# A change to a kernel

A Trainium2 kernel in raw Bass. Each change is traced through the code before it is run; then its result is given, and at the end why.

## The inputs

The reference program's inputs, by name, type and shape:

~~~text
x: float32 [12500, 32]
src: int32 [400000]
dst: int32 [400000]
edge_attr_3: float32 [400000, 3]
edge_attr_32: float32 [400000, 32]
edge_attr_4: float32 [400000, 4]
edge_attr_5: float32 [400000, 5]
edge_attr_8: float32 [400000, 8]
edge_weight1: float32 [400000, 1]
L0_gnn_W1: float32 [32, 64]
L0_gnn_b1: float32 [64]
L0_gnn_W2: float32 [64, 256]
L0_gnn_b2: float32 [256]
L0_gnn_si_w0: float32 [8, 8]
L0_gnn_si_w1: float32 [8, 8]
L1_gnn_W: float32 [6, 8, 8]
L2_gnn_W1: float32 [32, 64]
L2_gnn_b1: float32 [64]
L2_gnn_W2: float32 [64, 32]
L2_gnn_b2: float32 [32]
L3_gnn_W1: float32 [8, 64]
L3_gnn_b1: float32 [64]
L3_gnn_W2: float32 [64, 64]
L3_gnn_b2: float32 [64]
L3_gnn_W3: float32 [64, 256]
L3_gnn_b3: float32 [256]
L3_gnn_Ws: float32 [8, 8]
L3_gnn_Wv: float32 [8, 8]
~~~

## The kernel

This version passes the check below. Parts that the changes do not touch are left out, as marked.

~~~python
from contextlib import ExitStack
import concourse.bass as bass
import numpy as np
from concourse import mybir
F32 = mybir.dt.float32
I32 = mybir.dt.int32
U32 = mybir.dt.uint32
BF16 = mybir.dt.bfloat16
ALU = mybir.AluOpType
ACT = mybir.ActivationFunctionType
AX = mybir.AxisListType.X
DVE_ONLY = [mybir.EngineType.DVE]
NODES, EDGES, FEAT, MUL = 12500, 400000, 32, 8
P = 128
TILES = 5
BLOCK = TILES * P
SLOTS = 4
REAL_BLOCKS = EDGES // BLOCK
TURNS = -(-REAL_BLOCKS // SLOTS)
# ... lines 20 to 26 stand in the diff
SUPER = REAL_BLOCKS // SUPERS
STILES = SUPER * TILES
COVERED = 124
BY_CELL = COVERED * SUPER
ROWS_UNTIL = 12
BY_ROW = ROWS_UNTIL // 2
ROW_SLOTS = 2
FOUR = 4
CAP = 64
WIDTHS = ((28, 56), (56, 108), (84, 152), (COVERED, 216))
DSTS = WIDTHS[-1][1]
BINS = 100
PARTS = 3
SAME = 4
QUAD = 4
CELL_TILES = BINS * CAP // P
# ... lines 43 to 51 left out
HID = 64
WPATHS = 4 * MUL * MUL
HARM = 9
OUTER = 4 * FEAT + 5 * 3 * MUL
OCH = 125
NT = 125
NODE_TILES = NODES // NT
# ... lines 59 to 63 left out
V_V = 3 * MUL * MUL // 2
MSG = MUL + V_V + 3 * MUL
LO_SPLIT = REAL_BLOCKS // 125
def edge_order(a, fill=0):
    a = np.concatenate([a, np.full((BLOCKS * BLOCK - EDGES,) + a.shape[1:], fill, a.dtype)])
    a = a.reshape((BLOCKS, TILES, P) + a.shape[1:])
    a = np.moveaxis(a, 1, 2)
    return np.ascontiguousarray(np.concatenate([a, a[:SLOTS]]))
def edge_major(a):
    a = np.concatenate([a, np.zeros((BLOCKS * BLOCK - EDGES, a.shape[1]), a.dtype)])
    a = np.moveaxis(a.reshape(BLOCKS, BLOCK, -1), 1, 2)
# ... lines 75 to 86 left out
def message_sums():
    m = np.zeros((MSG, FEAT), np.float32)
# ... lines 89 to 150 left out
def build(nc, a, out):
    with ExitStack() as ctx:
# ... lines 153 to 156 left out
        lo_row = dram("lowest_target", [1, BLOCKS], F32)
# ... lines 158 to 161 left out
        k = {
            "nc": nc,
            "local": sb("local", [P, BLOCKS, TILES]),
            "iota0": sb("iota0", [P, WINDOW]),
            "lo": sb("lo", [1, BLOCKS]),
# ... lines 167 to 188 left out
        with ExitStack() as conv:
            held = lambda name, shape, dt: conv.enter_context(nc.sbuf_tensor(name, shape, dt))
            k["rest"] = held("rest", [P, BLOCKS, TILES], F32)
# ... lines 192 to 205 left out
def setup(nc, a, k, lo_row, span_row, self_w, self_scale):
    with ExitStack() as ctx:
        sb = lambda name, shape, dt=F32: ctx.enter_context(nc.sbuf_tensor(name, shape, dt))
        sem = lambda name: ctx.enter_context(nc.semaphore(name))
        by_block = sb("by_block", [125, LO_SPLIT, BLOCK], I32)
        by_block_f = sb("by_block_f", [125, LO_SPLIT, BLOCK])
        by_lane = sb("by_lane", [P, BLOCKS * TILES], I32)
# ... lines 213 to 216 left out
        none = sb("none", [1, BLOCKS - REAL_BLOCKS])
        lo_all = sb("lo_all", [P, BLOCKS])
# ... lines 219 to 229 left out
        with nc.Block() as block:
            @block.sync
            def _(sp):
                sp.dma_start(by_block[:, :, :], a["dst"].rearrange("(p b e) -> p b e", b=LO_SPLIT, e=BLOCK))\
# ... lines 234 to 242 left out
                sp.dma_start(lo_row[0:1, 0:REAL_BLOCKS].rearrange("o (p b) -> (o p) b", b=LO_SPLIT), lowest[:, :])\
                  .then_inc(lo_stored, 16)
                sp.dma_start(lo_row[0:1, REAL_BLOCKS:BLOCKS], none[:, :]).then_inc(lo_stored, 16)
# ... lines 246 to 248 left out
                sp.dma_start(lo_all[:, :], lo_row.broadcast_to([P, BLOCKS])).then_inc(lo_loaded, 16)
# ... lines 250 to 252 left out
            def _(pool):
# ... lines 254 to 257 left out
                pool.iota(k["iota0"][:, :], pattern=[[1, WINDOW]], base=0, channel_multiplier=0,
# ... lines 259 to 276 left out
            def _(act):
                for g, ps in enumerate(own_ps):
                    first, last = g * QUAD * QUAD, min((g + 1) * QUAD * QUAD, NODE_TILES)
                    act.wait_ge(own_mixed, g + 1)
                    nc.scalar.activation(k["u"][0:NT, first:last, :].rearrange("p j f -> p (j f)"),
                                         ps[:, 0:(last - first) * FEAT], ACT.Copy).then_inc(own_copied, 1)
                act.wait_ge(own_copied, len(own_ps))
            @block.vector
            def _(dve):
# ... lines 286 to 306 left out
                dve.tensor_tensor(k["local"][:, :, :], k["local"][:, :, :],
                                  lo_all[:, :, None].broadcast_to([P, BLOCKS, TILES]), ALU.subtract)\
# ... lines 309 to 313 left out
                by_super = lo_all[:, 0:REAL_BLOCKS].rearrange("p (s b) -> p s b", b=SUPER)
# ... lines 315 to 326 left out
def hold(engine, sem, value, passed):
    engine.wait_ge(sem, value)
    engine.sem_inc(passed, 1)
class Turns:
    def __init__(self, engine, k):
        self.engine = engine
        self.passes = engine.value_load(k["passes"][0:1, 0:1], min_val=0, max_val=NODES) // WINDOW + 1
    def flat(self):
        return self.engine.Fori(0, self.passes * TURNS, 1)
def load_blocks(sp, k, loads, used, loaded, ended):
    def fill(slot, block):
        for dst, src in loads:
            sp.dma_start(dst[slot], src(block)).then_inc(loaded[slot], 16)
# ... lines 340 to 342 left out
    with sp.Fori(0, turns.passes, 1) as p:
        with sp.Fori(0, TURNS, 1) as i:
            for s in range(SLOTS):
                sp.wait_ge(used, (p * TURNS + i) * SLOTS + s + 1)
                fill(s, i * SLOTS + (SLOTS + s))
    for s in range(SLOTS):
        hold(sp, loaded[s], (turns.passes * TURNS + 1) * (16 * len(loads)), ended)
# ... lines 350 to 358 left out
class Windows:
    def __init__(self, dve, k, iota, base_f, base, stepped, parts, lead=1, blocks=BLOCKS):
        self.dve, self.k, self.iota, self.base_f, self.base, self.stepped = dve, k, iota, base_f, base, stepped
        self.lead = lead
        if parts is None:
            dve.sem_inc(stepped, 1)
        else:
            dve.memset(k["acc"][0:parts[0], 0:parts[1], :], 0.0).then_inc(stepped, 1)
        dve.tensor_copy(iota[:, :], k["iota0"][:, :]).then_inc(stepped, 1)
        dve.memset(base_f[:, :], float(NODES)).then_inc(stepped, 1)
        dve.wait_ge(stepped, 3)
        dve.tensor_copy(base_f[:, lead:lead + blocks], k["lo"][:, 0:blocks]).then_inc(stepped, 1)
        dve.wait_ge(stepped, 4)
        dve.tensor_copy(base[:, :], base_f[:, :]).then_inc(stepped, 1)
        dve.wait_ge(stepped, 5)
    def next_window(self, p):
        dve = self.dve
        dve.tensor_scalar(self.iota[:, :], self.iota[:, :], float(WINDOW), None, ALU.add).then_inc(self.stepped, 1)
        dve.tensor_scalar(self.base_f[:, :], self.base_f[:, :], float(WINDOW), float(NODES), ALU.add, ALU.min)\
           .then_inc(self.stepped, 1)
        dve.wait_ge(self.stepped, p * 3 + 7)
        dve.tensor_copy(self.base[:, :], self.base_f[:, :]).then_inc(self.stepped, 1)
        dve.wait_ge(self.stepped, p * 3 + 8)
    def bases(self, at, count=SLOTS):
        return nc_values(self.k["nc"], self.base[0:1, bass.ds(at, count)])
    def one_hot(self, dst, block, local="local"):
        return self.dve.tensor_tensor(
            dst[:, :, :], self.iota[:, None, :].broadcast_to([P, TILES, WINDOW]),
            self.k[local][:, bass.ds(block, 1), :].rearrange("p b t -> p (b t)")[:, :, None]
            .broadcast_to([P, TILES, WINDOW]), ALU.is_equal)
def nc_values(nc, row):
    return nc.values_load_multi_w_load_instructions(row, engines=DVE_ONLY, min_val=0, max_val=NODES)[1]
def weighted_edges(nc, a, k, name, table, feats, fan_in, weights, biases, func):
    deep = len(weights) == 3
    halves = 2 if deep else 1
    fan_rows = halves * fan_in
    with ExitStack() as ctx:
        sb = lambda n, shape, dt=F32: ctx.enter_context(nc.sbuf_tensor(f"{name}_{n}", shape, dt))
        sem = lambda n: ctx.enter_context(nc.semaphore(f"{name}_{n}"))
        ring = lambda n, shape, dt=F32: [sb(f"{n}{s}", shape, dt) for s in range(SLOTS)]
        psum = lambda n, shape: ctx.enter_context(nc.psum_tensor(f"{name}_{n}_ps", shape, F32))
        idx, feat, sh = ring("idx", [P, TILES], I32), ring("feat", [fan_rows, BLOCK // halves]), ring("sh", [P, TILES, 4])
        rows, onehot, prod = ring("rows", [P, TILES, FEAT]), ring("onehot", [P, TILES, WINDOW]), ring("prod", [P, TILES, MSG])
        hidden = ring("hidden", [P, BLOCK])
        first = sb("first", [P, HALF])
        w_in, w_mid, w_out = sb("w_in", [fan_rows, halves * HID]), sb("w_mid", [P, 2, HID]), sb("w_out", [P, WPATHS])
        b_in, b_mid = sb("b_in", [halves * HID, 1]), sb("b_mid", [HID, 1])
        iota = sb("iota", [P, WINDOW])
        base_f, base = sb("base_f", [1, BEHIND + BLOCKS]), sb("base", [1, BEHIND + BLOCKS], I32)
        vsh = sb("vsh", [P, TILES, MUL, 3])
        scaled_pair = [sb(f"scaled{s}", [P, TILES, MUL + FEAT]) for s in range(2)]
        to_s = sb("to_s", [P, TILES, MUL, 2 * MUL])
        s_v = sb("s_v", [P, TILES, MUL, MUL])
        v_v = sb("v_v", [P, TILES, 3 * MUL, MUL])
        sums = sb("sums", [P, TILES, MUL])
        banks = [psum("weights0", [P, 3 * 512]), psum("weights1", [P, 3 * 512])]
        hid_ps = psum("hid", [P, 512])
        win_ps = psum("win", [P, 512])
        loaded, gathered = [sem(f"loaded{s}") for s in range(SLOTS)], [sem(f"gathered{s}") for s in range(SLOTS)]
        fed = [sem(f"fed{s}") for s in range(SLOTS)]
        params, ones = sem("params"), sem("ones")
        pre_ready, hidden_ready = sem("pre_ready"), sem("hidden_ready")
        w_ready, w_used = sem("w_ready"), sem("w_used")
        vec, summed, msg_ready, rows_scaled = sem("vec"), sem("summed"), sem("msg_ready"), sem("rows_scaled")
        spread, stepped = sem("spread"), sem("stepped")
        started, ended, held, zeroed = sem("started"), sem("ended"), sem("held"), sem("zeroed")
        PARAMS = 16 * (4 if not deep else 9)
        PER_BLOCK = 3 if deep else 2
        LAST_FEED = 1 if deep else 2
        EARLY = 3
        VEC = 5
        ZEROED = SLOTS + 3
        with nc.Block() as block:
            @block.sync
            def _(sp):
                sp.wait_ge(ones, ZEROED)
                for h in range(halves):
                    sp.dma_start(w_in[h * fan_in:(h + 1) * fan_in, h * HID:(h + 1) * HID], a[weights[0]]).then_inc(params, 16)
                    sp.dma_start(b_in[h * HID:(h + 1) * HID, :], a[biases[0]].rearrange("(h o) -> h o", o=1))\
                      .then_inc(params, 16)
                if deep:
                    for h in range(2):
                        sp.dma_start(w_mid[h * HID:(h + 1) * HID, h, :], a[weights[1]]).then_inc(params, 16)
                    sp.dma_start(b_mid[:, :], a[biases[1]].rearrange("(h o) -> h o", o=1)).then_inc(params, 16)
                sp.dma_start(w_out[0:HID, :], a[weights[-1]]).then_inc(params, 16)
                sp.dma_start(w_out[HID:HID + 1, :], a[biases[-1]].rearrange("(o n) -> o n", o=1)).then_inc(params, 16)
# ... lines 445 to 454 left out
                for s in range(EARLY):
                    sp.wait_ge(pre_ready, s * PER_BLOCK + LAST_FEED)
                    feed(s, 0 * SLOTS + (SLOTS + s))
                with sp.Fori(0, turns.passes, 1) as p:
                    with sp.Fori(0, TURNS - 1, 1) as i:
                        for s in range(SLOTS):
                            n = (p * TURNS + i) * SLOTS + s
                            sp.wait_ge(pre_ready, (n + EARLY) * PER_BLOCK + LAST_FEED)
                            feed((s + EARLY) % SLOTS, i * SLOTS + (SLOTS + s + EARLY))
                            sp.wait_ge(msg_ready, n + 1)
                            fill(s, i * SLOTS + (SLOTS + s))
                    for s in range(SLOTS):
                        n = (p * TURNS + (TURNS - 1)) * SLOTS + s
                        sp.wait_ge(pre_ready, (n + EARLY) * PER_BLOCK + LAST_FEED)
                        feed((s + EARLY) % SLOTS, 0 * SLOTS + (s + EARLY))
                        sp.wait_ge(msg_ready, n + 1)
                        fill(s, 0 * SLOTS + s)
                for s in range(SLOTS):
                    hold(sp, loaded[s], (turns.passes * TURNS + 1) * 32, ended)
                    hold(sp, fed[s], (turns.passes * TURNS + (1 + (s < EARLY))) * 16, ended)
# ... lines 475 to 477 left out
            @block.tensor
            def _(pe):
                def hidden_mm(b, slot, u):
                    if isinstance(b, int) and b * PER_BLOCK + u == 0:
                        pe.wait_ge(params, PARAMS)
                    else:
                        hold(pe, hidden_ready, b * PER_BLOCK + u, held)
                    if deep and u > 0:
                        mm = pe.matmul(hid_ps[0:HID, 0:HALF], w_mid[:, u - 1, :], first[:, :], start=True, stop=True)
                    else:
# ... lines 488 to 533 stand in the diff
                    for u in range(PER_BLOCK):
                        act.wait_ge(pre_ready, b * PER_BLOCK + u + 1)
                        if deep and u == 0:
                            step = nc.scalar.activation(first[:, :], hid_ps[:, 0:HALF], func, bias=b_in[:, 0:1])
                        else:
                            half = u - 1 if deep else u
                            step = nc.scalar.activation(
                                hidden[slot][0:HID, half * HALF:(half + 1) * HALF], hid_ps[0:HID, 0:HALF], func,
                                bias=(b_mid if deep else b_in)[:, 0:1])
# ... lines 543 to 553 stand in the diff
                    dve.memset(hidden[s][HID:, :], 0.0).then_inc(ones, 1)
                dve.memset(w_out[HID:, :], 0.0).then_inc(ones, 1)
                dve.memset(w_in[:, :], 0.0).then_inc(ones, 1)
                dve.memset(w_mid[:, :, :], 0.0).then_inc(ones, 1)
                dve.wait_ge(ones, ZEROED)
                for s in range(SLOTS):
                    dve.memset(hidden[s][HID:HID + 1, :], 1.0).then_inc(ones, 1)
                dve.wait_ge(params, PARAMS)
                dots = w_out[0:HID + 1, 0:2 * MUL * MUL].rearrange("h (o q i) -> h o q i", q=2, i=MUL)[:, :, 0, :]
                dve.tensor_scalar(dots, dots, float(1 / np.sqrt(3.0)), None, ALU.mult).then_inc(ones, 1)
# ... lines 564 to 577 stand in the diff
                        for s in range(SLOTS):
                            n = g * SLOTS + s
                            x, h, scaled = rows[s], sh[s], scaled_pair[s % 2]
                            harm = h[:, :, 1:4][:, :, None, :].broadcast_to([P, TILES, MUL, 3])
                            vecs = x[:, :, MUL:].rearrange("p t (i m) -> p t i m", m=3)
                            win.one_hot(onehot[s], i * SLOTS + s).then_inc(vec, 1)
                            dve.wait_ge(gathered[s], g * (16 * TILES) + 16 * TILES)
                            dve.wait_ge(loaded[s], g * 32 + 32)
                            dve.tensor_tensor(vsh[:, :, :, :], vecs, harm, ALU.mult).then_inc(vec, 1)
                            dve.tensor_tensor(scaled[:, :, MUL:], x[:, :, :],
                                              h[:, :, 0:1].broadcast_to([P, TILES, FEAT]), ALU.mult)\
                               .then_inc(rows_scaled, 1)
                            dve.wait_ge(w_ready, n + 1)
                            w = banks[s % 2][:, 0:TILES * WPATHS].rearrange("p (t n) -> p t n", t=TILES)
                            w_s = w[:, :, 0:2 * MUL * MUL].rearrange("p t (o i) -> p t o i", o=MUL)
                            w_sv = w[:, :, 2 * MUL * MUL:3 * MUL * MUL].rearrange("p t (o i) -> p t o i", o=MUL)
                            w_vv = w[:, :, 3 * MUL * MUL:].rearrange("p t (o i) -> p t o i", o=MUL)
                            dve.tensor_tensor(s_v[:, :, :, :], w_sv,
                                              x[:, :, None, 0:MUL].broadcast_to([P, TILES, MUL, MUL]), ALU.mult)
                            dve.wait_ge(vec, n * VEC + 2)
                            dve.tensor_reduce(scaled[:, :, 0:MUL], vsh[:, :, :, :], AX, ALU.add).then_inc(vec, 1)
                            dve.wait_ge(rows_scaled, n + 1)
                            for m in range(3):
                                v_m = scaled[:, :, 2 * MUL:].rearrange("p t (i m) -> p t m i", m=3)[:, :, m]
                                last = dve.tensor_tensor(
                                    v_v[:, :, m * MUL:(m + 1) * MUL, :], w_vv,
                                    v_m[:, :, None, :].broadcast_to([P, TILES, MUL, MUL]), ALU.mult)
                            last.then_inc(vec, 1)
                            dve.wait_ge(vec, n * VEC + 3)
                            dve.tensor_tensor(to_s[:, :, :, :], w_s,
                                              scaled[:, :, None, 0:2 * MUL].broadcast_to([P, TILES, MUL, 2 * MUL]),
                                              ALU.mult).then_inc(w_used, 1)
                            if s == 0:
                                bases = win.bases(i * SLOTS)
                            dve.wait_ge(w_used, n + 3)
                            dve.tensor_reduce(sums[:, :, :], s_v[:, :, :, :], AX, ALU.add).then_inc(vec, 1)
                            dve.tensor_reduce(prod[s][:, :, 0:MUL], to_s[:, :, :, :], AX, ALU.add)
# ... lines 615 to 628 stand in the diff
def coupled_edges(nc, a, k, table, cells, targets):
    with ExitStack() as ctx:
        sb = lambda n, shape, dt=F32: ctx.enter_context(nc.sbuf_tensor(f"coupled_{n}", shape, dt))
        sems = []
        sem = lambda n: sems.append(nc.alloc_semaphore(f"coupled_{n}")) or sems[-1]
        ring = lambda n, shape, dt=F32: [sb(f"{n}{s}", shape, dt) for s in range(DEEP)]
        bank = lambda n: ctx.enter_context(nc.psum_tensor(f"coupled_{n}", [P, 512], F32))
        idx, sh = ring("idx", [P, TILES], I32), ring("sh", [P, TILES, HARM])
        rows, onehot = ring("rows", [P, TILES, FEAT]), ring("onehot", [P, TILES, WINDOW])
        prod = ring("prod", [P, TILES, 2 * OCH])
        numbers_ps, place_ps = bank("numbers"), bank("place")
        iota, bin_of, rank = numbers_ps[:, 0:WINDOW], numbers_ps[:, P:P + STILES], numbers_ps[:, 2 * P:2 * P + STILES]
        BANK_OF = (0, 1, 0, 1, 2)
        harm_banks, win_banks = [bank(f"harm{b}") for b in range(3)], [bank(f"win{b}") for b in range(3)]
        harm = [harm_banks[b][:, 0:TILES * HARM] for b in BANK_OF]
        win_ps = [win_banks[b] for b in BANK_OF]
        base_f, base = sb("base_f", [1, LAG + REAL_BLOCKS]), sb("base", [1, LAG + REAL_BLOCKS], I32)
        loaded, gathered = [sem(f"loaded{s}") for s in range(DEEP)], [sem(f"gathered{s}") for s in range(DEEP)]
        msg_ready, spread, summed, stepped, ones = sem("msg_ready"), sem("spread"), sem("summed"), sem("stepped"), sem("ones")
        started, ended, harm_ready = sem("started"), sem("ended"), sem("harm_ready")
        ONES = 2 * DEEP + 3
        AT, LATER = STILES * BINS, STILES * (BINS + 2 * CAP)
# ... lines 651 to 653 left out
        at = spare[:, AT:LATER].rearrange("p (t c r) -> p t c r", c=2, r=CAP)
# ... lines 655 to 658 left out
        earlier, same_bin = sb("earlier", [P, P], BF16), sb("same_bin", [BINS, BINS], BF16)
        src_i = sb("src_i", [P, STILES], I32)
        src_f, src_row, src1 = (sb(n, [P, STILES]) for n in ("src_f", "src_row", "src1"))
        same, ahead, before, far = (sb(n, [P, STILES]) for n in ("same", "ahead", "before", "far"))
        dst1 = sb("dst1", [P, SUPER, TILES])
        cell, dst = sb("cell", [BINS, 2, CAP], BF16), sb("dst", [P, CELL_TILES, SAME], BF16)
# ... lines 665 to 672 left out
        with nc.Block() as block:
            @block.sync
            def _(sp):
# ... lines 676 to 685 left out
                def store_dst(i, turn):
                    sp.wait_ge(dst_copied, turn + 2)
                    sp.dma_start(targets[bass.ds(i, 1)].rearrange("o p c -> (o p) c"),
                                 dst[:, :, :].rearrange("p t c -> p (t c)")).then_inc(dst_stored, 16)
                def round_of(g, i, following):
                    n = g * DEEP + DEEP
                    sp.wait_ge(msg_ready, n + 1)
                    fill(0, following * DEEP)
                    sp.wait_ge(msg_ready, n + 2)
# ... lines 695 to 698 left out
                    sp.wait_ge(msg_ready, n + 3)
                    fill(2, following * DEEP + 2)
                    store_dst(i, g)
                    for s in range(3, DEEP):
                        sp.wait_ge(msg_ready, n + (s + 1))
# ... lines 704 to 733 left out
            def _(pe):
                def scatter(g, s):
                    pe.wait_ge(msg_ready, g * DEEP + (s + 1 + DEEP))
                    for c in range(2):
                        for t in range(TILES):
                            mm = pe.matmul(win_ps[s][0:OCH, c * WINDOW:(c + 1) * WINDOW],
                                           prod[s][:, t, c * OCH:(c + 1) * OCH], onehot[s][:, t, :],
                                           start=(t == 0), stop=(t == TILES - 1))
                    mm.then_inc(spread, 1)
                def place(g):
                    pe.wait_ge(at_ready, g + 1)
                    pe.wait_ge(copied, g + 1)
                    for t in range(STILES):
                        mm = pe.matmul(cell_ps, in_bin[:, t, :], at[:, t, :, :].rearrange("p c r -> p (c r)"),
# ... lines 748 to 764 left out
                pe.sem_inc(spread, LAG)
                pe.sem_inc(turned, 1)
                pe.wait_ge(ones, ONES)
# ... lines 768 to 779 left out
            def _(act):
                def harmonics(g, s):
                    act.wait_ge(loaded[s], g * 32 + 32)
                    act.wait_ge(msg_ready, g * DEEP + s + (DEEP + 1 - BEFORE[s]))
# ... lines 784 to 791 left out
                def copy_dst(g):
                    act.wait_ge(turned, g + 2)
                    act.wait_ge(dst_stored, g * 16 + 16)
                    nc.scalar.activation(dst[:, :, :], dst_ps[:, :, None].broadcast_to([P, CELL_TILES, SAME]), ACT.Copy)\
                      .then_inc(dst_copied, 1)
                def numbers_at_rank(g):
                    act.wait_ge(rank_ready, g + 1)
                    dst1_flat = dst1[:, :, :].rearrange("p b t -> p (b t)")
                    for t in range(STILES):
                        nc.scalar.activation(at[:, t, 0, :], at_rank[:, t, :], ACT.Copy, scale=src1[:, t:t + 1])
                        last = nc.scalar.activation(at[:, t, 1, :], at_rank[:, t, :], ACT.Copy,
                                                    scale=dst1_flat[:, t:t + 1])
                    last.then_inc(at_ready, 1)
                passes = Turns(act, k).passes
                act.sem_inc(msg_ready, DEEP)
                act.sem_inc(copied, 1)
                act.sem_inc(dst_copied, 1)
                act.sem_inc(cell_stored, 16)
                act.sem_inc(dst_stored, 16)
                act.wait_ge(set_up, 1)
                act.sem_inc(at_ready, 1)
# ... lines 813 to 825 left out
            def _(dve):
                for s in range(DEEP):
                    dve.memset(prod[s][:, :, OUTER:OUTER + 1], 1.0).then_inc(ones, 1)
                    dve.memset(prod[s][:, :, OUTER + 1:], 0.0).then_inc(ones, 1)
                for some in win_banks:
                    dve.memset(some[:, 0:2 * WINDOW], 0.0).then_inc(ones, 1)
# ... lines 832 to 837 left out
                win = Windows(dve, k, iota, base_f, base, stepped, (P, 2), LAG, REAL_BLOCKS)
                dve.wait_ge(ones, ONES)
                dve.wait_ge(step, ONCE)
                dve.sem_inc(set_up, 1)
                dve.sem_inc(summed, 1)
                passes = Turns(dve, k).passes
                def add_window(spread_to, adds, s, at):
                    dve.wait_ge(spread, spread_to)
                    dve.wait_ge(summed, adds + 1)
                    dst = k["acc"][0:OCH, :, bass.ds(at, WINDOW)]
                    dve.tensor_tensor(dst, dst, win_ps[s][0:OCH, 0:2 * WINDOW].rearrange("p (c w) -> p c w", c=2),
                                      ALU.add).then_inc(summed, 1)
# ... lines 850 to 876 left out
                def ranks_of_super(g, i):
                    base = g * STEPS + ONCE
                    tiles = [P, STILES, CAP]
# ... lines 880 to 895 left out
                    dve.tensor_tensor(at_rank[:, :, :], k["from0"][:, None, 0:CAP].broadcast_to(tiles),
                                      rank[:, :, None].broadcast_to(tiles), ALU.is_equal).then_inc(rank_ready, 1)
                    dve.tensor_scalar(k["covered"][:, bass.ds(i, 1), :].rearrange("p o t -> p (o t)"), rank[:, :],
                                      float(CAP), -GONE, ALU.is_lt, ALU.mult).then_inc(step, 1)
                with dve.Fori(0, passes, 1) as p:
                    with dve.Fori(0, ROUNDS, 1) as i:
                        g = p * ROUNDS + i
                        for s in range(DEEP):
                            n = g * DEEP + s
                            x, h = rows[s], harm[s].rearrange("p (t c) -> p t c", t=TILES)
                            if s == 0:
                                bases = win.bases(i * DEEP, DEEP)
                            win.one_hot(onehot[s], i * DEEP + s)
                            add_window(n + 1, n + p * LAG, (s - LAG) % DEEP, bases[s])
                            dve.wait_ge(gathered[s], g * (16 * TILES) + 16 * TILES)
                            dve.wait_ge(harm_ready, n + 1)
                            dve.tensor_tensor(
                                prod[s][:, :, 0:4 * FEAT].rearrange("p t (c f) -> p t c f", c=4),
                                h[:, :, 0:4][:, :, :, None].broadcast_to([P, TILES, 4, FEAT]),
                                x[:, :, None, :].broadcast_to([P, TILES, 4, FEAT]), ALU.mult)
                            dve.tensor_tensor(
                                prod[s][:, :, 4 * FEAT:OUTER].rearrange("p t (c f) -> p t c f", c=5),
                                h[:, :, 4:9][:, :, :, None].broadcast_to([P, TILES, 5, 3 * MUL]),
                                x[:, :, None, MUL:].broadcast_to([P, TILES, 5, 3 * MUL]), ALU.mult)\
                                .then_inc(msg_ready, 1)
# ... lines 921 to 924 left out
                    last = win.bases(REAL_BLOCKS, LAG)
                    for j in range(LAG):
                        add_window((p + 1) * REAL_BLOCKS + j + 1, (p + 1) * REAL_BLOCKS + p * LAG + j,
                                   (j - LAG) % DEEP, last[j])
                    win.next_window(p)
        nc.clear_and_free_semaphores(sems)
        nc.all_engine_barrier()
class Rest:
    def __init__(self, engine, k):
        self.passes = engine.value_load(k["rest_passes"][0:1, 0:1], min_val=0, max_val=NODES) // WINDOW + 1
        self.turns = engine.value_load(k["rest_turns"][0:1, 0:1], min_val=1, max_val=TURNS)
def count_rest(nc, k, missed_row):
    with ExitStack() as ctx:
        sb = lambda n, shape, dt=F32: ctx.enter_context(nc.sbuf_tensor(f"missed_{n}", shape, dt))
        sems = []
        sem = lambda n: sems.append(nc.alloc_semaphore(f"missed_{n}")) or sems[-1]
        flags = sb("flags", [P, REAL_BLOCKS, TILES])
# ... lines 942 to 944 left out
        with nc.Block() as block:
# ... lines 946 to 953 left out
            def _(dve):
                dve.tensor_copy(k["rest"][:, REAL_BLOCKS:, :], k["local"][:, REAL_BLOCKS:, :]).then_inc(step, 1)
                dve.tensor_scalar(widest_f[:, :], k["passes"][:, :], 0.0, None, ALU.add).then_inc(step, 1)
                dve.tensor_scalar(flags[:, BY_CELL:, :], k["local"][:, BY_CELL:REAL_BLOCKS, :], float(WINDOW), -GONE,
# ... lines 958 to 962 left out
                dve.tensor_tensor(k["rest"][:, BY_CELL:REAL_BLOCKS, :], k["local"][:, BY_CELL:REAL_BLOCKS, :],
                                  flags[:, BY_CELL:, :], ALU.add).then_inc(step, 1)
                dve.wait_ge(step, 5)
                dve.tensor_scalar(flags[:, :, :], k["rest"][:, 0:REAL_BLOCKS, :], -GONE / 2, None, ALU.is_gt)\
# ... lines 967 to 974 left out
                dve.tensor_scalar(turns_f[:, :], total[:, :], float(TURNS - 1), 1.0, ALU.mult, ALU.add).then_inc(step, 1)
# ... lines 976 to 1004 left out
def cell_sweep(nc, a, k, name, cells, targets, table):
    with ExitStack() as ctx:
        sb = lambda n, shape, dt=F32: ctx.enter_context(nc.sbuf_tensor(f"{name}_{n}", shape, dt))
        sems = []
        sem = lambda n: sems.append(nc.alloc_semaphore(f"{name}_{n}")) or sems[-1]
        psum = lambda n, shape: ctx.enter_context(nc.psum_tensor(f"{name}_{n}_ps", shape, F32))
# ... lines 1011 to 1017 left out
        rows_ps = [psum(f"rows{b}", [P, 512]) for b in range(PACKS // 2)]
        sum_ps = pair(psum, "sum", [P, 512])
        src_loaded = [sem(f"src_loaded{h}") for h in range(2)]
        params, zeroed, numbered = sem("params"), sem("zeroed"), pair(lambda n, _: sem(n), "numbered", None)
        current = pair(lambda n, shape: sb(n, shape, BF16), "current", [P, HALF_TILES, SAME])
        row_ready, dst_ready = sem("row_ready"), sem("dst_ready")
        gathered, copied, spread, summed = sem("gathered"), sem("copied"), sem("spread"), sem("summed")
        HALF_PACKS = PACKS // 2
        idx = sb("idx", [P, BY_ROW, TILES], I32)
        onehot = pair(sb, "onehot", [P, TILES, WINDOW])
        fetched = [sb(f"fetched{q}", [P, TILES, FEAT]) for q in range(ROW_SLOTS)]
        win_ps = psum("win", [P, 512])
# ... lines 1030 to 1032 left out
        REAL_ROW = REAL_BLOCKS - BY_CELL
# ... lines 1034 to 1043 left out
        with nc.Block() as block:
# ... lines 1045 to 1080 left out
            def _(pe):
# ... lines 1082 to 1092 left out
                def scatter(n, g, width):
                    h, b = g // HALF_PACKS, g % HALF_PACKS
                    if g % HALF_PACKS == 0:
                        pe.wait_ge(dst_ready, n * 2 + h + 1)
                        pe.wait_ge(summed, n * 2 + h + 1)
# ... lines 1098 to 1102 left out
                    mm.then_inc(spread, 1)
                def spread_rows(i, q):
# ... lines 1105 to 1107 left out
                    for t in range(TILES):
                        mm = pe.matmul(win_ps[0:FEAT, 0:WINDOW], fetched[q][:, t, :], onehot[q][:, t, :],
                                       start=(t == 0), stop=(t == TILES - 1))
                    mm.then_inc(win_spread, 1)
                def supers(i, width, with_rows, last):
                    for s in range(FOUR):
                        n = i * FOUR + s
                        for g in range(PACKS):
                            if not (last and s == FOUR - 1 and g + AHEAD >= PACKS):
# ... lines 1117 to 1120 left out
                pe.sem_inc(gathered, PACKS)
                pe.sem_inc(spread, PACKS)
                pe.wait_ge(zeroed, 1 + PACKS // 2)
# ... lines 1124 to 1127 left out
            def _(act):
                act.sem_inc(copied, HALF_PACKS)
                with act.Fori(0, COVERED, 1) as n:
                    for g in range(PACKS):
                        b = g % HALF_PACKS
                        act.wait_ge(gathered, n * PACKS + g + 1 + PACKS)
                        act.wait_ge(spread, n * PACKS + g + 1 + HALF_PACKS)
# ... lines 1135 to 1138 left out
            def _(dve):
                dve.memset(idx[:, REAL_ROW:, :], 0).then_inc(padded, 1)
                dve.memset(k["acc"][:, 0, :], 0.0).then_inc(zeroed, 1)
                for b in range(PACKS // 2):
                    dve.memset(rows[b][:, :, wide:], 0.0).then_inc(zeroed, 1)
                dve.sem_inc(summed, 2)
                dve.wait_ge(zeroed, 1 + PACKS // 2)
                def half(n, h, width):
# ... lines 1147 to 1150 left out
                    dve.wait_ge(spread, n * PACKS + (h + 1) * HALF_PACKS)
# ... lines 1152 to 1157 left out
                def add(n, h, at, width):
                    dve.wait_ge(spread, n * PACKS + (h + 1) * HALF_PACKS + PACKS)
                    dve.wait_ge(summed, n * 2 + h + 2)
                    dst = k["acc"][:, 0, bass.ds(at, width)]
                    dve.tensor_tensor(dst, dst, sum_ps[h][0:PARTS * FEAT, 0:width], ALU.add).then_inc(summed, 1)
                def one_hot(j, q):
                    rows = k["local"][:, bass.ds(j + BY_CELL, 1), :].rearrange("p b t -> p (b t)")
                    wide_hot = [P, TILES, WINDOW]
                    dve.tensor_tensor(onehot[q][:, :, :], k["iota0"][:, None, :].broadcast_to(wide_hot),
                                      rows[:, :, None].broadcast_to(wide_hot), ALU.is_equal).then_inc(hot, 1)
                def add_rows(n, j, at):
                    dve.wait_ge(win_spread, j + 1)
                    dve.wait_ge(summed, n * 2 + 4)
                    dst = k["acc"][0:FEAT, 0, bass.ds(at, WINDOW)]
                    dve.tensor_tensor(dst, dst, win_ps[0:FEAT, 0:WINDOW], ALU.add).then_inc(win_added, 1)
                def super_of(n, width, next_width, j=None, q=0, rows_before=BY_ROW):
                    row = j is not None
                    if row:
                        one_hot(j, q)
                    half(n, 1, width)
                    at = nc_values(nc, k["add_at"][0:1, bass.ds(n, 1), 0:1 + row].rearrange("o n c -> o (n c)"))
                    dve.wait_ge(win_added, rows_before + 1)
                    add(n, 0, at[0], width)
                    if next_width is not None:
                        half(n + 1, 0, next_width)
                    add(n, 1, at[0], width)
                    if row:
                        add_rows(n, j, at[1])
# ... lines 1186 to 1196 left out
                dve.sem_inc(win_added, 1)
                half(0, 0, WIDTHS[0][1])
                for part, (first, until, width) in enumerate(segments()):
                    last = WIDTHS[part + 1][1] if until < COVERED else None
# ... lines 1201 to 1204 left out
                    supers(until // FOUR - 1, width, until <= ROWS_UNTIL, last)
        nc.clear_and_free_semaphores(sems)
        nc.all_engine_barrier()
def conv_edges(nc, a, k, name, table):
    with ExitStack() as ctx:
        sb = lambda n, shape, dt=F32: ctx.enter_context(nc.sbuf_tensor(f"{name}_{n}", shape, dt))
        sem = lambda n: ctx.enter_context(nc.semaphore(f"{name}_{n}"))
        ring = lambda n, shape, dt=F32: [sb(f"{n}{s}", shape, dt) for s in range(SLOTS)]
        idx = ring("idx", [P, TILES], I32)
        rows, onehot = ring("rows", [P, TILES, FEAT]), ring("onehot", [P, TILES, WINDOW])
        iota, base_f, base = sb("iota", [P, WINDOW]), sb("base_f", [1, BLOCKS + SLOTS]), sb("base", [1, BLOCKS + SLOTS], I32)
        win_ps = [ctx.enter_context(nc.psum_tensor(f"{name}_win{b}", [P, 512], F32)) for b in range(2)]
        loaded, gathered = [sem(f"loaded{s}") for s in range(SLOTS)], [sem(f"gathered{s}") for s in range(SLOTS)]
        msg_ready, spread, summed, stepped = sem("msg_ready"), sem("spread"), sem("summed"), sem("stepped")
        started, ended = sem("started"), sem("ended")
        with nc.Block() as block:
            @block.sync
            def _(sp):
# ... lines 1223 to 1227 left out
                with sp.Fori(0, rest.passes, 1) as p:
                    with sp.Fori(0, rest.turns, 1) as i:
                        for s in range(SLOTS):
                            sp.wait_ge(spread, (p * TURNS + i) * SLOTS + s + 1)
                            fill(s, i * SLOTS + (SLOTS + s))
                for s in range(SLOTS):
                    hold(sp, loaded[s], (rest.passes - 1) * (16 * TURNS) + (rest.turns + 1) * 16, ended)
            @block.gpsimd
            def _(pool):
                rest = Rest(pool, k)
                with pool.Fori(0, rest.passes, 1) as p:
                    with pool.Fori(0, rest.turns, 1) as i:
                        for s in range(SLOTS):
                            hold(pool, loaded[s], (p * TURNS + i + 1) * 16, started)
# ... lines 1242 to 1247 left out
            def _(pe):
                rest = Rest(pe, k)
                with pe.Fori(0, rest.passes, 1) as p:
                    with pe.Fori(0, rest.turns, 1) as i:
                        g = p * TURNS + i
                        for s in range(SLOTS):
                            n = g * SLOTS + s
                            if s == 0:
                                pe.wait_ge(summed, n + 1)
                            else:
                                pe.wait_ge(summed, n)
                            pe.wait_ge(msg_ready, n + 1)
                            pe.wait_ge(gathered[s], g * (16 * TILES) + 16 * TILES)
                            for t in range(TILES):
                                mm = pe.matmul(win_ps[s % 2][0:FEAT, 0:WINDOW], rows[s][:, t, :], onehot[s][:, t, :],
                                               start=(t == 0), stop=(t == TILES - 1))
                            mm.then_inc(spread, 1)
            @block.vector
            def _(dve):
                win = Windows(dve, k, iota, base_f, base, stepped, None)
                dve.sem_inc(summed, 1)
                rest = Rest(dve, k)
                def add_window(n, s, at):
                    dve.wait_ge(summed, n + 1)
                    dve.wait_ge(spread, n + 1)
                    dst = k["acc"][0:FEAT, 0, bass.ds(at, WINDOW)]
                    dve.tensor_tensor(dst, dst, win_ps[s % 2][0:FEAT, 0:WINDOW], ALU.add).then_inc(summed, 1)
                with dve.Fori(0, rest.passes, 1) as p:
                    with dve.Fori(0, rest.turns, 1) as i:
                        g = p * TURNS + i
                        bases = win.bases(i * SLOTS + 1)
                        for s in range(SLOTS):
                            n = g * SLOTS + s
                            win.one_hot(onehot[s], i * SLOTS + s, "rest").then_inc(msg_ready, 1)
                            if s > 0:
                                add_window(n - 1, s - 1, bases[s - 1])
                        add_window(g * SLOTS + (SLOTS - 1), SLOTS - 1, bases[SLOTS - 1])
                    win.next_window(p)
# ... lines 1286 to 1292 left out
def node_phase(nc, name):
    ctx = ExitStack()
    sb = lambda n, shape, dt=F32: ctx.enter_context(nc.sbuf_tensor(f"{name}_{n}", shape, dt))
    sem = lambda n: ctx.enter_context(nc.semaphore(f"{name}_{n}"))
    psum = lambda n, shape: ctx.enter_context(nc.psum_tensor(f"{name}_{n}_ps", shape, F32))
    return ctx, sb, sem, psum
LEAD = 2
def groups(engine):
    with engine.Fori(0, GROUPS // 2, 1) as turn:
        for slot in range(2):
            yield turn * 2 + slot, slot
# ... lines 1304 to 1342 left out
def weighted_nodes(nc, a, k, name, table, agg_scale):
    ctx, sb, sem, psum = node_phase(nc, f"{name}_nodes")
    with ctx:
        sums, ends = pair(sb, "sums", [MSG, GROUP, NT]), sb("ends", [MSG, FEAT])
        b = norm_buffers(sb)
        y_ps = pair(psum, "y", [NT, 512])
# ... lines 1349 to 1351 left out
        with nc.Block() as block:
# ... lines 1353 to 1357 left out
            def _(pe):
                pe.sem_inc(mixed, LEAD)
# ... lines 1360 to 1368 left out
            def _(act):
                def copies(g, s):
                    return nc.scalar.activation(sums[s][:, :, :], acc_columns(k, MSG, 0, g), ACT.Copy)
# ... lines 1372 to 1378 left out
            def _(dve):
                dve.sem_inc(done, LEAD * STEPS)
# ... lines 1381 to 1389 left out
def coupled_nodes(nc, a, k, u_table):
    ctx, sb, sem, psum = node_phase(nc, "coupled_nodes")
    with ctx:
# ... lines 1393 to 1396 left out
        y_ps = pair(psum, "y", [NT, 512])
# ... lines 1398 to 1400 left out
        with nc.Block() as block:
# ... lines 1402 to 1407 left out
            def _(pe):
                pe.sem_inc(mixed, LEAD)
# ... lines 1410 to 1432 left out
            def _(dve):
                dve.sem_inc(done, LEAD * STEPS)
# ... lines 1435 to 1448 left out
def conv1_nodes(nc, a, k, u_table):
    ctx, sb, sem, psum = node_phase(nc, "conv1_nodes")
    with ctx:
# ... lines 1452 to 1454 left out
        agg_ps, o_ps = psum("agg", [NT, 512]), psum("o", [NT, 512])
        zt_ps, h_ps = psum("zt", [P, 512]), [psum(f"h{e}", [P, 512]) for e in range(2)]
# ... lines 1457 to 1462 left out
        with nc.Block() as block:
# ... lines 1464 to 1479 left out
            def _(pe):
# ... lines 1481 to 1488 left out
                def turn(g):
# ... lines 1490 to 1492 left out
                    for c, tiles in enumerate(quads()):
# ... lines 1494 to 1498 left out
                def first_layer(g):
# ... lines 1500 to 1502 left out
                    for e, n in enumerate(PAIRS):
                        half = slice(e * 2 * FEAT, (e + 1) * 2 * FEAT)
# ... lines 1505 to 1507 left out
                def second_layer(g):
# ... lines 1509 to 1511 left out
                    for e, n in enumerate(PAIRS):
                        for c in range(n):
                            at = (c * QUAD + e * 2) * FEAT
# ... lines 1515 to 1575 left out
def conv2_nodes(nc, a, k, table, self_w, self_scale):
    ctx, sb, sem, psum = node_phase(nc, "conv2_nodes")
    with ctx:
# ... lines 1579 to 1590 left out
        with nc.Block() as block:
# ... lines 1592 to 1667 left out
            def _(dve):
                dve.sem_inc(done, LEAD * STEPS)
# ... lines 1670 to 1685 left out
def kernel(**inputs):
# ... lines 1687 to 1690 left out
    dst = np.concatenate([v["dst"], np.full(BLOCKS * BLOCK - EDGES, -1, v["dst"].dtype)])
# ... lines 1692 to 1720 left out
~~~

## The check

Each version is built for the chip and then run in the instruction-level simulator with its race detector on. The run must end, and the outputs must be finite and agree with the reference within bounds. A version can fail by a data race, a semaphore race, a deadlock, NaN or inf, wrong values, a read of memory that it has not written, or a refusal by the build. The simulator fills memory that was never written with NaN and refuses most reads of bytes that still belong to an earlier tile.

## Change 1, to the kernel above

~~~diff
--- before.py
+++ after.py
@@ -20,7 +20,7 @@
 BLOCKS = TURNS * SLOTS
 DEEP = 5
 LAG = 2
-BEHIND = 1
+BEHIND = 2
 ROUNDS = REAL_BLOCKS // DEEP
 WINDOW = 64
 SUPERS = 125
@@ -488,46 +488,49 @@
                         mm = pe.matmul(hid_ps[0:halves * HID, 0:HALF], w_in[:, :], feat[slot][:, u * HALF:(u + 1) * HALF],
                                        start=True, stop=True)
                     mm.then_inc(pre_ready, 1)
-                def weight_mm(b, slot, bank, tiles):
-                    for t in tiles:
-                        if t == 0:
-                            pe.wait_ge(hidden_ready, (b + 1) * PER_BLOCK)
-                            if not isinstance(b, int):
-                                pe.wait_ge(w_used, b + 1)
-                        mm = pe.matmul(banks[bank][:, t * WPATHS:(t + 1) * WPATHS],
-                                       hidden[slot][:, t * P:(t + 1) * P], w_out[:, :], start=True, stop=True)
-                        if t == TILES - 1:
-                            mm.then_inc(w_ready, 1)
-                def both(b_h, slot_h, turn_h, b_w, slot_w, bank_w):
+                def weight_gate(b):
+                    pe.wait_ge(hidden_ready, (b + 1) * PER_BLOCK)
+                    if not isinstance(b, int) or b >= 2:
+                        pe.wait_ge(w_used, b + 1)
+                def weight_mm(slot, bank, t):
+                    mm = pe.matmul(banks[bank][:, t * WPATHS:(t + 1) * WPATHS],
+                                   hidden[slot][:, t * P:(t + 1) * P], w_out[:, :], start=True, stop=True)
+                    if t == TILES - 1:
+                        mm.then_inc(w_ready, 1)
+                def both(b_h, slot_h, turn_h, b_w, slot_w, bank_w, spread_of=None):
                     pe.wait_ge(fed[slot_h], turn_h * 16 + 16)
                     hidden_mm(b_h, slot_h, 0)
-                    weight_mm(b_w, slot_w, bank_w, [0, 1])
-                    hidden_mm(b_h, slot_h, 1)
-                    weight_mm(b_w, slot_w, bank_w, [2, 3])
-                    if deep:
-                        hidden_mm(b_h, slot_h, 2)
-                    weight_mm(b_w, slot_w, bank_w, [4])
+                    weight_gate(b_w)
+                    if spread_of is not None:
+                        n, s, p = spread_of
+                        pe.wait_ge(summed, n + p * BEHIND + 2)
+                        pe.wait_ge(msg_ready, n + 1)
+                    for t in range(TILES):
+                        weight_mm(slot_w, bank_w, t)
+                        if spread_of is not None:
+                            mm = pe.matmul(win_ps[0:MSG, s % 2 * WINDOW:(s % 2 + 1) * WINDOW],
+                                           prod[s][:, t, :], onehot[s][:, t, :],
+                                           start=(t == 0), stop=(t == TILES - 1))
+                            if t == TILES - 1:
+                                mm.then_inc(spread, 1)
+                        if t == 1:
+                            hidden_mm(b_h, slot_h, 1)
+                        if deep and t == 3:
+                            hidden_mm(b_h, slot_h, 2)
                 turns = Turns(pe, k)
                 pe.sem_inc(spread, BEHIND)
                 pe.wait_ge(ones, ZEROED + SLOTS + 1)
                 pe.wait_ge(fed[0], 16)
                 for u in range(PER_BLOCK):
                     hidden_mm(0, 0, u)
-                both(1, 1, 0, 0, 0, 0)
-                both(2, 2, 0, 1, 1, 1)
+                for b in range(3):
+                    both(b + 1, b + 1, 0, b, b, b % 2)
                 with pe.Fori(0, turns.passes, 1) as p:
                     with pe.Fori(0, TURNS, 1) as i:
                         g = p * TURNS + i
                         for s in range(SLOTS):
                             n = g * SLOTS + s
-                            both(n + 3, (s + 3) % SLOTS, g + (s + 3) // SLOTS, n + 2, (s + 2) % SLOTS, s % 2)
-                            pe.wait_ge(summed, n + p * BEHIND + 2)
-                            pe.wait_ge(msg_ready, n + 1)
-                            for t in range(TILES):
-                                mm = pe.matmul(win_ps[0:MSG, 0:WINDOW],
-                                               prod[s][:, t, :], onehot[s][:, t, :],
-                                               start=(t == 0), stop=(t == TILES - 1))
-                            mm.then_inc(spread, 1)
+                            both(n + 4, s, g + 1, n + 3, (s + 3) % SLOTS, (s + 3) % 2, (n, s, p))
             @block.scalar
             def _(act):
                 def block_act(b, slot):
@@ -543,11 +546,11 @@
                         step.then_inc(hidden_ready, 1)
                 turns = Turns(act, k)
                 act.wait_ge(params, PARAMS)
-                for s in range(3):
+                for s in range(SLOTS):
                     block_act(s, s)
                 with turns.flat() as g:
                     for s in range(SLOTS):
-                        block_act(g * SLOTS + s + 3, (s + 3) % SLOTS)
+                        block_act(g * SLOTS + s + SLOTS, s)
             @block.vector
             def _(dve):
                 for s in range(SLOTS):
@@ -564,14 +567,14 @@
                 win = Windows(dve, k, iota, base_f, base, stepped, (P, 1), BEHIND)
                 dve.sem_inc(summed, 1)
                 dve.sem_inc(w_used, 2)
-                dve.memset(win_ps[:, 0:WINDOW], 0.0).then_inc(zeroed, 1)
+                dve.memset(win_ps[:, 0:BEHIND * WINDOW], 0.0).then_inc(zeroed, 1)
                 dve.wait_ge(zeroed, 1)
                 turns = Turns(dve, k)
-                def add_window(spread_to, adds, at):
+                def add_window(spread_to, adds, at, half):
                     dve.wait_ge(spread, spread_to)
                     dve.wait_ge(summed, adds + 1)
                     dst = k["acc"][:, 0, bass.ds(at, WINDOW)]
-                    dve.tensor_tensor(dst, dst, win_ps[:, 0:WINDOW], ALU.add).then_inc(summed, 1)
+                    dve.tensor_tensor(dst, dst, win_ps[:, half * WINDOW:(half + 1) * WINDOW], ALU.add).then_inc(summed, 1)
                 with dve.Fori(0, turns.passes, 1) as p:
                     with dve.Fori(0, TURNS, 1) as i:
                         g = p * TURNS + i
@@ -615,14 +618,14 @@
                             dve.tensor_tensor(
                                 prod[s][:, :, MUL:MUL + V_V].rearrange("p t (o i) -> p t o i", i=MUL // 2),
                                 v_v[:, :, :, 0:MUL // 2], v_v[:, :, :, MUL // 2:], ALU.add)
-                            add_window(n + 1, n + p * BEHIND, bases[s])
+                            add_window(n + 1, n + p * BEHIND, bases[s], s % BEHIND)
                             dve.wait_ge(vec, n * VEC + 5)
                             dve.tensor_tensor(prod[s][:, :, MUL + V_V:].rearrange("p t (o m) -> p t o m", m=3),
                                               sums[:, :, :, None].broadcast_to([P, TILES, MUL, 3]), harm,
                                               ALU.mult).then_inc(msg_ready, 1)
                     last = win.bases(BLOCKS, BEHIND)
                     for j in range(BEHIND):
-                        add_window((p + 1) * BLOCKS + j + 1, (p + 1) * BLOCKS + p * BEHIND + j, last[j])
+                        add_window((p + 1) * BLOCKS + j + 1, (p + 1) * BLOCKS + p * BEHIND + j, last[j], j)
                     win.next_window(p)
 def one(src, b, to="b p t -> p (b t)"):
     return src[bass.ds(b, 1)].rearrange(to)
~~~

### Trace

1. Hunks in order.
 - `BEHIND` goes 1 to 2. It sizes `base_f` and `base`, and sets the pre-increment of `spread`, the `summed` offsets and the tail adds.
 - PE: `weight_mm` is split into `weight_gate` and a per-tile matmul. Window matmuls interleave with weight matmuls. The prologue runs three `both` calls, and the loop calls `both(n + 4, ..., n + 3, ...)`. Touched: `banks`, `hid_ps`, `win_ps`, `w_used`, `w_ready`, `hidden_ready`, `fed`, `summed`, `msg_ready`, `spread`.
 - ACT: four leading blocks instead of three, then block `g * SLOTS + s + SLOTS` into slot `s`.
 - DVE: the memset covers 128 columns of `win_ps`, and `add_window` gets a half.
 - DVE loop and tail pass `s % BEHIND` and `j`.

2. Are `base` and the lookups in range? `Windows(..., BEHIND)` copies `lo` to columns 2 onward of a row of 2+BLOCKS columns, and the memset fills the first two with NODES. `win.bases(i * SLOTS)` at block n gives the base of block n-2. The tail `win.bases(BLOCKS, BEHIND)` reads columns BLOCKS and BLOCKS+1, the last two blocks. REAL_BLOCKS is 625, TURNS is 157 and BLOCKS is 628, so the row grows by 4 bytes. This is closed by `dve.memset(base_f[:, :], float(NODES))`.

3. Do halves and counts agree? PE adds 2 to `spread` at the start. The DVE add at n waits `spread >= n+1`, so windows 0 to n-2 are finished, and it reads half n%2, which is window n-2's half. At n=0 and n=1 it reads the zeros of `win_ps[:, 0:BEHIND * WINDOW]`. BLOCKS is even, so tail j=0 reads half 0 for window 626 and j=1 reads half 1 for window 627. PE waits `summed >= n + 2p + 2`. `summed` starts at 1, and the add at n raises it to n+2+2p. Half n%2 is therefore read before it is overwritten, byte for byte.

4. Does interleaving spoil accumulation? Windows use `win_ps`, weights the two three-bank tensors and hidden matmuls `hid_ps`, eight banks in all. The Trainium skill's PSUM page says a first matmul clears written bits over its bank; only one window group is open in `win_ps` at a time, and the other half is already complete. Weight matmuls are single-matmul groups. The partial sums survive.

5. Prologue. Hidden 0 is computed, then `both` pairs hidden 1, 2, 3 with weights 0, 1, 2 into banks 0, 1, 0. Weights 0 and 1 need no release. Weight 2 waits `w_used >= 3`, while DVE starts it at 2, so block 0's `to_s` multiply releases it. DVE reaches that with `w_ready >= 1` from weight 0, before its first `add_window`. The prologue runs through. ACT does blocks 0 to 3 and then n+4, matching `hidden_mm`.

6. Feeds. At n=0 PE waits `fed[0] >= 32` for block 4. The sync queue's early feed into slot 0 waits only for `pre_ready` of block 0. Block n+7 is fed at sync iteration n after block n+3's matmuls, and the wait for message n follows that feed. The body of `feed` is left out; the printed waits close no cycle here. `hidden[s]` for block n+4 is written after matmuls that follow weight n in program order, and the tensor engine page says matmuls complete in that order.

7. First loop trip, n=0: weight 3 waits `w_used >= 4`, that is 2 plus DVE blocks 0 and 1. The window then waits `summed >= 2` and `msg_ready >= 1`, both given by DVE block 0. Block 1's multiply needs `w_ready >= 2`, from the prologue. PE proceeds. Middle, n=300 in pass 0: weight 303 waits `w_used >= 304`, given by DVE block 301. That block needs weight 301, issued at n=298, and DVE's add at 300 needs window 298, also from iteration 298. PE proceeds.

8. Last trip of pass 0, n=627: the call is `both(631, ..., 630, ...)`. `weight_gate(630)` runs `pe.wait_ge(w_used, b + 1)`, a wait for 631. Who raises `w_used` to 631? DVE gives `dve.sem_inc(w_used, 2)` plus one `.then_inc(w_used, 1)` per block. After blocks 0 to 627 it stands at 630. The 631st comes from block 628, the first of pass 1, if that exists.

9. Can DVE reach block 628? Before it lies the tail: `add_window((p + 1) * BLOCKS + j + 1, ...)` with j=1 waits `spread >= 630`. `spread` is 2 plus finished windows, so 630 needs window 627. Window 627's matmuls stand after `weight_gate(b_w)` in the same `both` call, on the in-order PE queue. PE waits for DVE's block 628, and DVE waits for PE's window 627. With a single pass, block 628 does not exist at all.

10. Did the old loop have this wait? It asked for weight n+2, so at n=627 it waited `w_used >= 630`, which block 627 supplies. The extra block of lead makes it 631. No printed line of this function increments `w_used` otherwise; the sync lines left out show nothing either way.

11. Bank sharing, now that halves share one 2 KiB bank. At n=0 PE starts window 0 in half 0 after DVE block 1's `to_s` multiply. DVE then runs its reductions and the add at 1, which reads half 1 after `spread >= 2`, already true. Nothing orders that read against window 0's writes. The PSUM page says a TensorE write and a VectorE read of one bank and quadrant collide even at disjoint columns. This fault is real and appears early, but its report depends on overlap and on a check made by bank rather than by bytes.

12. Weighing: the last-trip cycle holds on every schedule, with 631 required and 630 available. The unordered accesses of step 11 touch different columns and are the second candidate, which could be reported earlier. The forecast is a hang at the end of the first pass, with a bank conflict as the main alternative.

Verdict before the run: it deadlocks (chance of passing: 3 in 100).

### Result

The version failed with a data race.

~~~text
PsumBankConflict: PSUM bank conflict (core 0): DVE READ(weighted0_win_ps) and the earlier PE WRITE(weighted0_win_ps) both use PSUM bank 7, partitions 0-31, and nothing orders them: the earlier instruction is PE instruction #53 and engine DVE is only synchronized with PE instructions through #41.
Prior Instruction I-638 :  PE Matmult out=[dt.float32@weighted0_win_ps_set:[[512, 128], [1, 64]]] in=[dt.float32@weighted0_onehot0_set+64:[[320, 128], [1, 64]], dt.float32@weighted0_prod0_set+128:[[640, 128], [1, 128]]] start_tensor_calc=False stop_tensor_calc=False tile_size=(128, 128) tile_position=(0, 0) 
Current Instruction I-1045 : DVE TensorTensor out=[dt.float32@acc_first_set:R[DVE_tmp_1048][[12716, 128], [1, 64]]] in=[dt.float32@acc_first_set:R[DVE_tmp_1048][[12716, 128], [1, 64]], dt.float32@weighted0_win_ps_set+64:[[512, 128], [1, 64]]] op=AluOpType.add  update:S[weighted0_summed]++1
~~~

## Trying a fix

Step 11 found it: I-1045 reads half 1 (`+64`) of bank 7, synchronized through #41, while PE's #53, I-638, writes half 0. Each add must wait for the preceding window too, capped in the tail. Steps 8 and 9 also hold: weights must lead by two blocks.

~~~diff
--- before.py
+++ after.py
@@ -524,6 +524,9 @@
                 for u in range(PER_BLOCK):
                     hidden_mm(0, 0, u)
-                for b in range(3):
+                for b in range(2):
                     both(b + 1, b + 1, 0, b, b, b % 2)
+                pe.wait_ge(fed[3], 16)
+                for u in range(PER_BLOCK):
+                    hidden_mm(3, 3, u)
                 with pe.Fori(0, turns.passes, 1) as p:
                     with pe.Fori(0, TURNS, 1) as i:
@@ -531,5 +534,5 @@
                         for s in range(SLOTS):
                             n = g * SLOTS + s
-                            both(n + 4, s, g + 1, n + 3, (s + 3) % SLOTS, (s + 3) % 2, (n, s, p))
+                            both(n + 4, s, g + 1, n + 2, (s + 2) % SLOTS, s % 2, (n, s, p))
             @block.scalar
             def _(act):
@@ -619,5 +622,5 @@
                                 prod[s][:, :, MUL:MUL + V_V].rearrange("p t (o i) -> p t o i", i=MUL // 2),
                                 v_v[:, :, :, 0:MUL // 2], v_v[:, :, :, MUL // 2:], ALU.add)
-                            add_window(n + 1, n + p * BEHIND, bases[s], s % BEHIND)
+                            add_window(n + BEHIND, n + p * BEHIND, bases[s], s % BEHIND)
                             dve.wait_ge(vec, n * VEC + 5)
                             dve.tensor_tensor(prod[s][:, :, MUL + V_V:].rearrange("p t (o m) -> p t o m", m=3),
@@ -626,5 +629,5 @@
                     last = win.bases(BLOCKS, BEHIND)
                     for j in range(BEHIND):
-                        add_window((p + 1) * BLOCKS + j + 1, (p + 1) * BLOCKS + p * BEHIND + j, last[j], j)
+                        add_window((p + 1) * BLOCKS + BEHIND, (p + 1) * BLOCKS + p * BEHIND + j, last[j], j)
                     win.next_window(p)
 def one(src, b, to="b p t -> p (b t)"):
~~~

Add n now follows window n-1, and the existing `summed` wait puts window n after add n, so bank 7 has one user at a time. At n=627 the weight gate asks for 630, which block 627 supplies; the tail also asks for 630. Hidden blocks keep their lead of four. The new risk is a count in the prologue, where block 3 now runs alone and likely relies on the left-out first feed of slot 3. The counts balance, so a pass is expected. Chance of passing: 87 in 100.

The patched version passed the check.

The pass confirms the patch as a whole; the new waits of the adds and the smaller lead of the weights were not tested apart, the hang was never reached, and the patched version was not run on a chip. The fault is cured, but no add now overlaps a window, so the second half buys no overlap, and weights lose one block of lead. "weights must lead by two blocks" is too strong: window 627 before the gate, plus one final `w_used` increment, would also do.

## Why change 1 failed

Order is owed by bank and quadrant, not by bytes: the message and the Trainium skill's PSUM page both give it. Before the change, a lead of one made each add's `spread` wait require the preceding window to finish, and the `summed` wait held the next one back.

A second rule, for the hang: a wait may not need a count that is given only after the waiting engine's own later work.

A chip would be harmed when the two overlap: that page reports wrong reads and status 1004 for a TensorE write against a VectorE read at disjoint columns.

The trace in hindsight. Step 11 found the very pair, but step 12 ranked it below the hang. Step 11 assumed that "its report depends on overlap and on a check made by bank rather than by bytes". The check is made by bank, as the message shows, but its report needs no overlap: a missing order is enough. The ranking should have gone by time: the unordered pair stands at blocks 0 and 1, while the hang needs n=627.

Step 3's "byte for byte" is correct about data but does not answer the bank rule.

The hang of steps 8 to 10 recounts correctly, but the first run stopped before reaching it. The patched version lacks it: its gate at n=627 asks for the 630 that block 627 supplies, and its tail adds ask for no more than the windows of the pass can give.

To carry over. When a PSUM buffer is double-buffered by columns within one bank, check that any two accesses of that bank and quadrant by different engines, reads and writes alike, are still ordered, and that a larger pre-increment does not satisfy a wait on which that order rests. When two faults are found, rank an unordered pair in the first trips ahead of a hang at the end of the loop.
